# A change to a kernel

A Trainium2 kernel in raw Bass. Each change is traced through the code before it is run; then its result is given, and at the end why.

## The inputs

From the reference program:

~~~python
kernel_name = 'mk_adaln_ffn_d2_seqx_r4_35e4f6'
~~~

The reference program's inputs, by name, type and shape:

~~~text
x: float32 [8, 256, 1024]
itok_B_1_14: int32 [8]
itok_B_1_7: int32 [8]
L0_cond_weight: float32 [16, 1024, 1024]
L0_ffn_gamma: float32 [1024]
L0_ffn_beta: float32 [1024]
L0_ffn_w1: float32 [1024, 1024]
L0_ffn_b1: float32 [1024]
L0_ffn_w3: float32 [1024, 1024]
L0_ffn_b3: float32 [1024]
L1_cond_weight: float32 [1024, 1024]
L1_cond_bias: float32 [1024]
L1_cond_lora_a_weights: float32 [8, 16, 1024]
L1_cond_lora_b_weights: float32 [8, 1024, 16]
L1_cond_scaling_factors: float32 [8]
L1_ffn_W_res: float32 [16, 1024]
L1_ffn_W_pre: float32 [4, 1024]
L1_ffn_W_post: float32 [4, 1024]
L1_ffn_H_res_base: float32 [4, 4]
L1_ffn_H_pre_base: float32 [4]
L1_ffn_H_post_base: float32 [4]
L1_ffn_gate: float32 [1]
L1_ffn_W_branch: float32 [256, 256]
~~~

## The kernel

This version passes the check below. Parts that the changes do not touch are left out, as marked.

~~~python
from contextlib import ExitStack
import concourse.bass as bass
from concourse import mybir
F32 = mybir.dt.float32
F32R = mybir.dt.float32r
BF16 = mybir.dt.bfloat16
I32 = mybir.dt.int32
ALU = mybir.AluOpType
ACT = mybir.ActivationFunctionType
AX = mybir.AxisListType
P = 128
LN_EPS = 1e-5
# ... lines 13 to 18 left out
def adaln_ffn(nc, x_tok, x_tr, cond_w, ids_cond, ids_lora, gamma, beta, w1, b1, w3, b3, base_w, base_w_nat,
              lora_a, lora_bt, lora_b_nat, bias_row, bias_col, scaling, head_w, head_base, gate, branch_w, out):
    NB, _, NTOK, D = x_tok.shape
    KC = D // P
    PAIRS = KC // 2
    S = NTOK * P
    NT = NB * NTOK
    H2 = D // 2
    NA, RANK = lora_bt.shape[0], lora_bt.shape[1]
    NS = 4
    C = D // NS
    NH = head_w.shape[2]
    NR = NS * NS
    LO, LZ = 2 * 32, 3 * 32
    VC = 32
# ... lines 34 to 39 stand in the diff
    y_dram = nc.dram_tensor("y_scratch", (NT, P, D), F32).ap()
    sw_dram = nc.dram_tensor("wscale_scratch", (2, KC, P), F32).ap()
    c_dram = nc.dram_tensor("lorahead_scratch", (NA, RANK, NH), F32).ap()
    cb_dram = nc.dram_tensor("biashead_scratch", (1, NH), F32).ap()
    def wait(eng, sem, n):
        if isinstance(n, int) and n <= 0:
            return
        eng.wait_ge(sem, n)
    with ExitStack() as ctx:
        def sb_in(c, name, shape, dt):
            return c.enter_context(nc.sbuf_tensor(name, shape, dt))
        part_w = ctx.enter_context(ExitStack())
        w_hi = [sb_in(part_w, f"w_hi{i}", [P, 2, D], F32R) for i in range(PAIRS)]
        w_lo = [sb_in(part_w, f"w_lo{i}", [P, 2, D], F32R) for i in range(PAIRS)]
        rest = ctx.enter_context(ExitStack())
        def sb(name, shape, dt):
            return sb_in(rest, name, shape, dt)
        def sem(name):
# ... lines 58 to 64 stand in the diff
        zall = sb("zall", [P, NT, NH], F32)
        hbase = sb("hbase", [P, NH], F32)
        ids = sb("ids", [1, 2, NB], I32)
        gate_c = sb("gate_c", [P, 4], F32)
        round_c = sb("round_c", [P, 2], F32)
# ... lines 70 to 78 stand in the diff
        V_GAMMA, V_BETA, V_SW1, V_B1, V_SW3, V_B3 = range(6)
        hbuf = [sa(f"hbuf{t}", [P, D], F32) for t in range(NTOK)]
        gbuf = [sa(f"gbuf{t}", [P, D], F32) for t in range(NTOK)]
        x1buf = [sa(f"x1buf{t}", [P, D], F32) for t in range(NTOK)]
        xres = sa("xres", [P, NTOK, D], F32)
# ... lines 84 to 91 left out
        ST = len(stage)
# ... lines 93 to 95 left out
        part_a.close()
        estage = sb("estage", [LZ, D + NH], F32)
        es = sb("es", [P, D + NH], F32R)
        e_scale = sb("e_scale", [LZ, 1], F32)
        ls = sb("ls", [P, S], F32R)
# ... lines 101 to 121 stand in the diff
        ka = [sb(f"ka{i}", [P, HG, NS], F32) for i in range(2)]
        kb = [sb(f"kb{i}", [P, HG, NS], F32) for i in range(2)]
        hres = [sb(f"hres{g}", [P, GROUP, NS, NS], F32) for g in range(2)]
# ... lines 125 to 131 stand in the diff
        part_w.close()
        ny = [sb_in(ctx, f"ny{i}", [P, D], F32) for i in range(GROUP)]
        nr = [sb_in(ctx, f"nr{i}", [P, D], F32) for i in range(GROUP)]
        hflat = [h[:, :, :, :].rearrange("p t i j -> p (t i j)") for h in hres]
        vec_ld, ids_ld, ones_set = sem("vec_ld"), sem("ids_ld"), sem("ones_set")
        id_zero, id_set = sem("id_zero"), sem("id_set")
        misc_ld, wb_split, b_set, b_ld = sem("misc_ld"), sem("wb_split"), sem("b_set"), sem("b_ld")
        st_ld = [sem(f"st_ld{i}") for i in range(ST)]
        st_max, st_inv, st_q, st_T, st_ev = sem("st_max"), sem("st_inv"), sem("st_q"), sem("st_T"), sem("st_ev")
# ... lines 141 to 147 stand in the diff
        t3_done, e3_done, m3_done, o3_done = sem("t3_done"), sem("e3_done"), sem("m3_done"), sem("o3_done")
        g_pre, g_act, g_step = sem("g_pre"), sem("g_act"), sem("g_step")
        xr_ld, xb3_done, x1_done = sem("xr_ld"), sem("xb3_done"), sem("x1_done")
        x1_st = [sem(f"x1_st{t}") for t in range(NTOK)]
        x1n_ld = [sem(f"x1n_ld{t}") for t in range(NTOK)]
        xt_done, xh_done, xl_done = sem("xt_done"), sem("xh_done"), sem("xl_done")
        a_ld, a_hi, a_lo, e_ld, e_hi, e_lo = sem("a_ld"), sem("a_hi"), sem("a_lo"), sem("e_ld"), sem("e_hi"), sem("e_lo")
        ll_done, f_done, ls_done = sem("ll_done"), sem("f_done"), sem("ls_done")
        l1_done, lg_done, y_ev, ss_done = sem("l1_done"), sem("lg_done"), sem("y_ev"), sem("ss_done")
        hd_step, hd_sqrt, hd_exp, xp_step = sem("hd_step"), sem("hd_sqrt"), sem("hd_exp"), sem("xp_step")
        xpT_done, xph_done, xpl_done, br_done = sem("xpT_done"), sem("xph_done"), sem("xpl_done"), sem("br_done")
        xrb_ld, rr_done = sem("xrb_ld"), sem("rr_done")
# ... lines 160 to 169 left out
        gate_step, gate_exp = sem("gate_step"), sem("gate_exp")
# ... lines 171 to 180 left out
        @block.sync
        def _(sp):
# ... lines 183 to 200 stand in the diff
                elif m >= ST:
                    sp.wait_ge(v_mm, m - ST + 1 - NW)
                src = (w1, w3, base_w_nat)[m // KC]
                sp.dma_start(stage[m % ST], src[m % KC]).then_inc(st_ld[m % ST], 16)
            def load_xres(s):
                wait(sp, x1_done, NTOK * s)
                sp.dma_start(xres[:, :, :], x_tok[bass.ds(s, 1), :, :, :].rearrange("a p t n -> (a p) t n")).then_inc(xr_ld, 16)
            def store_x1(s, t):
                sp.wait_ge(x1_done, NTOK * s + t + 1)
                sp.dma_start(x1_dram[bass.ds(NTOK * s + t, 1), :, :].rearrange("a p n -> (a p) n"),
                             x1buf[t][:, :]).then_inc(x1_st[t], 16)
# ... lines 212 to 224 left out
            sp.wait_ge(v_mm, KC)
            load_xres(0)
            load_w(2, 0)
            load_w(2, 1)
            sp.wait_ge(c_sb, 2)
# ... lines 230 to 262 stand in the diff
                a = sp.value_load(ids[0:1, 1, bass.ds(b, 1)], min_val=0, max_val=NA - 1)
                wait(sp, a_lo, b)
                sp.dma_start(a_st[:, :, :], lora_a[bass.ds(a, 1), :, :, :].rearrange("a p c r -> (a p) c r")).then_inc(a_ld, 16)
                wait(sp, e_lo, b)
                for r in (0, 32, 64):
                    sp.dma_start(estage[r:r + RANK, 0:D], lora_bt[bass.ds(a, 1), :, :].rearrange("a r n -> (a r) n")).then_inc(e_ld, 16)
                    sp.dma_start(estage[r:r + RANK, D:D + NH], c_dram[bass.ds(a, 1), :, :].rearrange("a r n -> (a r) n")).then_inc(e_ld, 16)
                    sp.dma_start(e_scale[r:r + RANK, :], scaling[bass.ds(a, 1), :].to_broadcast([RANK, 1])).then_inc(e_ld, 16)
            def load_xr(b):
                for t in range(NTOK):
                    wait(sp, r_st[t], 16 * b)
                    sp.dma_start(xr[t][:, :], x1_dram[bass.ds(NTOK * b + t, 1), :, :].rearrange("a p n -> (a p) n")
                                 ).then_inc(xrb_ld, 16)
# ... lines 276 to 285 left out
            def step_b(b, first=False, last=False):
                if not first:
                    store_y(b - 1)
                if not last:
                    for t in range(NTOK):
                        load_x1n(b + 1, t)
                    load_lora(b + 1)
# ... lines 293 to 307 stand in the diff
            def load_mix(j):
                i = j % MIX
                sp.dma_start(my[i], y_dram[j]).then_inc(my_ld[i], 16)
# ... lines 311 to 313 left out
                sp.dma_start(nr[i][:, :], r_dram[GROUP + i]).then_inc(n_ld[i], 16)
# ... lines 315 to 321 stand in the diff
            for i in range(GROUP - NTOK):
# ... lines 323 to 344 left out
            for i in range(MIX):
                sp.wait_ge(o_st[i], GROUP // MIX * 16)
            sp.wait_ge(n_st, 16 * GROUP)
        @block.gpsimd
        def _(pool):
            nc.gpsimd.memset(ident[:, :], 0.0).then_inc(id_zero, 1)
# ... lines 351 to 381 stand in the diff
                                        ALU.subtract).then_inc(a_lo, 1)
            with pool.Fori(0, NB) as b:
# ... lines 384 to 396 stand in the diff
                    act.wait_ge(st_T, 2 * m + h + 1)
                    nc.scalar.activation(wq[:, 4 * h:4 * h + 4, (m % KC) * P:(m % KC + 1) * P],
                                         PS[:, T_BANK + h, :].rearrange("p (c n) -> p c n", c=4),
# ... lines 400 to 409 stand in the diff
                    act.dma_start(w24[:, :, :], head_w).then_inc(misc_ld, 16)
                    act.dma_start(bcol[:, :], bias_col).then_inc(misc_ld, 16)
# ... lines 412 to 421 stand in the diff
                nc.scalar.activation(hbuf[t][:, :].rearrange("p (b n) -> p b n", b=2), PS[:, 2 * t:2 * t + 2, :],
                                     ACT.Copy).then_inc(l0_evac, 1)
            def ln_root(s, t):
                j = NTOK * s + t
                act.wait_ge(ln_step, LN_OPS * j + 4)
                nc.scalar.activation(lnst[:, t, 3:4], lnst[:, t, 2:3], ACT.Sqrt).then_inc(ln_sqrt, 1)
            def quant1(s, t):
                act.wait_ge(ln_step, LN_OPS * (NTOK * s + t + 1))
                nc.scalar.activation(hbuf[t][:, :], hbuf[t][:, :], ACT.Identity, bias=round_c[:, 0:1],
                                     scale=lnst[:, t, 9:10]).then_inc(q1_done, 1)
            def gelu(s, t):
                act.wait_ge(g_pre, NTOK * s + t + 1)
                nc.scalar.activation(gbuf[t][:, :], gbuf[t][:, :], ACT.Gelu).then_inc(g_act, 1)
            def quant2(s, t):
                act.wait_ge(g_step, G_OPS * (NTOK * s + t + 1))
                nc.scalar.activation(gbuf[t][:, :], gbuf[t][:, :], ACT.Identity, bias=round_c[:, 0:1],
                                     scale=q2st[:, t, 2:3]).then_inc(q2_done, 1)
            def evac_T(s, t, which):
# ... lines 440 to 442 left out
                else:
                    act.wait_ge(m1_done, 4 * s + 2 * t + 2)
# ... lines 445 to 449 left out
            evac_l0(0, 0)
# ... lines 451 to 458 stand in the diff
            nc.scalar.activation(csb[:, 0, :], PS[:, 4, 0:NH], ACT.Copy).then_inc(c_sb, 1)
            nc.scalar.activation(csb[0:1, 1, :], PS[0:1, 4, NH:2 * NH], ACT.Copy).then_inc(c_sb, 1)
# ... lines 461 to 506 stand in the diff
                    wait(act, l1_done, 4 * (b - 1) + 2 * t + 2)
                    nc.scalar.activation(xT_hi[:, 4 * h:4 * h + 4, t * P:(t + 1) * P],
                                         PS[:, T_BANK + h, :].rearrange("p (c n) -> p c n", c=4), ACT.Copy).then_inc(xh_done, 1)
            def lora_hi(b):
                act.wait_ge(a_ld, 16 * (b + 1))
                wait(act, ll_done, b)
                nc.scalar.activation(av_hi[:, :, 0:RANK], a_st[:, :, :], ACT.Copy).then_inc(a_hi, 1)
# ... lines 514 to 534 left out
            def head_exp(b):
                act.wait_ge(hd_step, HD_OPS * b + 11)
                nc.scalar.activation(hp[:, :, :, :], sm[:, :, :, :], ACT.Exp).then_inc(hd_exp, 1)
            def evac_xp(b):
                act.wait_ge(xpT_done, b + 1)
# ... lines 540 to 547 stand in the diff
                if not first:
# ... lines 549 to 555 left out
                if not last:
                    evac_xT(b + 1, 1)
                square(b, 1)
                head_root(b)
                head_exp(b)
# ... lines 561 to 568 stand in the diff
                act.wait_ge(sk_step, SK_OPS * g + 3)
                nc.scalar.activation(ska[:, 1], ska[:, 0], ACT.Ln).then_inc(sk_exp, 1)
                act.wait_ge(sk_step, SK_OPS * g + 6)
                nc.scalar.activation(hres[g][:, :, :, :], hres[g][:, :, :, :], ACT.Exp).then_inc(sk_exp, 1)
            step_b(0, first=True)
# ... lines 574 to 607 left out
        @block.tensor
# ... lines 609 to 625 stand in the diff
                for h in range(2):
                    wait(pe, st_ev, 2 * (m - 1) + h + 1)
                    for c in range(4):
                        tr = pe.transpose(PS[:, T_BANK + h, c * P:(c + 1) * P],
# ... lines 630 to 636 stand in the diff
                else:
                    pe.wait_ge(e1_done, 4 * s + 2 + h + 1)
            def o_bank_free(s, t, which, h):
                if t == 1:
                    pe.wait_ge(o1_done if which == 1 else o3_done, 4 * s + h + 1)
                elif which == 1:
                    wait(pe, o3_done, 4 * (s - 1) + 2 + h + 1)
                else:
                    pe.wait_ge(o1_done, 4 * s + 2 + h + 1)
            def transposes(s, t, which):
                q, done, src = (q1_done, t1_done, hbuf) if which == 1 else (q2_done, t3_done, gbuf)
                pe.wait_ge(q, NTOK * s + t + 1)
                for h in range(2):
                    t_bank_free(s, t, which, h)
                    for c in range(4):
                        tr = pe.transpose(PS[:, T_BANK + h, c * P:(c + 1) * P],
                                          src[t][:, (4 * h + c) * P:(4 * h + c + 1) * P], ident[:, :])
                    tr.then_inc(done, 1)
            def product(s, t, which):
                ev, done, wq = (e1_done, m1_done, w1q) if which == 1 else (e3_done, m3_done, w3q)
                pe.wait_ge(ev, 4 * s + 2 * t + 2)
                for h in range(2):
                    o_bank_free(s, t, which, h)
                    for c in range(KC):
                        mm = pe.matmul(PS[:, O_BANK + h, :], qT[t][:, c, :], wq[:, c, h * H2:(h + 1) * H2],
                                       start=(c == 0), stop=(c == KC - 1))
                    mm.then_inc(done, 1)
# ... lines 664 to 670 left out
            for c in range(KC):
                pe.wait_ge(st_ld[c % ST], 16 * ((NW + c) // ST + 1))
                for h in range(2):
                    mm = pe.matmul(PS[0:NH, O_BANK + h, :], w24[:, c, :], stage[c % ST][:, h * H2:(h + 1) * H2],
# ... lines 675 to 677 left out
            for c in range(KC):
                mm = pe.matmul(PS[:, 4, 0:NH], bnat[:, c * P:(c + 1) * P], w24[:, c, :], start=(c == 0), stop=(c == KC - 1))
            mm.then_inc(c_mm, 1)
            for c in range(KC):
                mm = pe.matmul(PS[0:1, 4, NH:2 * NH], bcol[:, c:c + 1], w24[:, c, :], start=(c == 0), stop=(c == KC - 1))
            mm.then_inc(c_mm, 1)
            pe.wait_ge(v_sb, 1)
# ... lines 685 to 725 stand in the diff
                    tr.then_inc(xt_done, 1)
# ... lines 727 to 740 stand in the diff
                        pe.matmul(PS[:, 2 * t + h, :], xx[:, c, t * P:(t + 1) * P],
                                  ws[c // 2][:, c % 2, h * H2:(h + 1) * H2],
                                  start=(c == 0 and xx is xT_hi and ws is w_hi), stop=False)
            def low_rank(b, t, h):
                pe.wait_ge(ls_done, b + 1)
                pe.wait_ge(e_lo, b + 1)
                pe.matmul(PS[:, 2 * t + h, :], ls[:, t * P:(t + 1) * P], es[:, h * H2:(h + 1) * H2],
                          start=False, stop=True).then_inc(l1_done, 1)
            def heads(b):
                wait(pe, xpl_done, b)
                for t in range(NTOK):
                    pe.matmul(PS[:, LG_BANK, t * NH:(t + 1) * NH], fbuf[:, t * P:(t + 1) * P], ident[:, VC:VC + NH],
                              start=True, stop=False)
                    mm = pe.matmul(PS[:, LG_BANK, t * NH:(t + 1) * NH], ls[:, t * P:(t + 1) * P], es[:, D:D + NH],
                                   start=False, stop=True)
                mm.then_inc(lg_done, 1)
# ... lines 757 to 763 left out
            def branch(b):
                pe.wait_ge(wb_split, 2)
                pe.wait_ge(xpl_done, b + 1)
                for t in range(NTOK):
                    for c in range(2):
                        for xx, ws in ((xpT_hi, wb_hi), (xpT_hi, wb_lo), (xpT_lo, wb_hi)):
# ... lines 770 to 778 stand in the diff
                if not first:
                    branch_transposes(b - 1)
                base(b, 0, 1)
                low_rank(b, 0, 0)
                low_rank(b, 0, 1)
# ... lines 784 to 786 left out
                low_rank(b, 1, 0)
                heads(b)
                if not last:
                    x_transposes(b + 1, 0)
                base(b, 1, 1)
# ... lines 792 to 799 stand in the diff
            branch(NB - 1)
            def mix(k):
                if k < GROUP:
                    pe.wait_ge(my_ld[k % MIX], 32 * (k // MIX + 1))
# ... lines 804 to 815 left out
                for q in range(NS):
                    pe.wait_ge(dg_done, NS * k + q + 1)
                    for r in range(NS):
                        mm = pe.matmul(PS[:, b + q // 2, (q % 2) * C:(q % 2 + 1) * C], dg[k % 2][:, q * NS + r, :],
# ... lines 820 to 824 left out
        def _(dve):
# ... lines 826 to 845 left out
            def layer_norm(s, t):
# ... lines 847 to 877 left out
            def finish_w1(s, t):
# ... lines 879 to 895 left out
            def finish_w3(s, t):
                j = NTOK * s + t
                wait(dve, x1_st[t], 16 * s)
                for h in range(2):
                    dve.wait_ge(m3_done, 2 * j + h + 1)
                    nc.vector.scalar_tensor_tensor(out=x1buf[t][:, h * H2:(h + 1) * H2], in0=PS[:, O_BANK + h, :],
                                                   scalar=q2st[:, t, 1:2], in1=vecs[:, V_SW3, h * H2:(h + 1) * H2],
                                                   op0=ALU.mult, op1=ALU.mult).then_inc(o3_done, 1)
                dve.wait_ge(o3_done, 2 * j + 2)
                dve.wait_ge(xb3_done, j + 1)
# ... lines 906 to 932 stand in the diff
                    nc.vector.tensor_tensor(xT_lo[:, 4 * h:4 * h + 4, t * P:(t + 1) * P],
                                            PS[:, T_BANK + h, :].rearrange("p (c n) -> p c n", c=4),
                                            xT_hi[:, 4 * h:4 * h + 4, t * P:(t + 1) * P], ALU.subtract).then_inc(xl_done, 1)
# ... lines 936 to 993 left out
            def distribute(b):
                dve.wait_ge(xrb_ld, 16 * NTOK * (b + 1))
                dve.wait_ge(br_done, b + 1)
                for t in range(NTOK):
                    for r in range(NS):
                        ins = nc.vector.scalar_tensor_tensor(out=xr[t][:, r * C:(r + 1) * C], in0=PS[:, LL_BANK, t * C:(t + 1) * C],
# ... lines 1000 to 1007 stand in the diff
            nc.vector.memset(ls[:, :].bitcast(F32), 0.0).then_inc(b_zero, 1)
# ... lines 1009 to 1027 stand in the diff
                return v.rearrange("p t (o j) -> p t o j", o=1).to_broadcast([P, n, NS, NS])
            chain = [slice(i * HG, (i + 1) * HG) for i in range(2)]
# ... lines 1030 to 1088 left out
            def step_b(b, first=False, last=False, sink=False):
# ... lines 1090 to 1137 left out
def kernel(**inputs):
# ... lines 1139 to 1141 left out
    I = {k: np.asarray(v) for k, v in inputs.items()}
# ... lines 1143 to 1147 left out
    heads = np.concatenate([I["L1_ffn_W_res"], I["L1_ffn_W_pre"], I["L1_ffn_W_post"]])
# ... lines 1149 to 1186 left out
~~~

## The check

Each version is built for the chip and then run in the instruction-level simulator with its race detector on. The run must end, and the outputs must be finite and agree with the reference within bounds. A version can fail by a data race, a semaphore race, a deadlock, NaN or inf, wrong values, a read of memory that it has not written, or a refusal by the build. The simulator fills memory that was never written with NaN and refuses most reads of bytes that still belong to an earlier tile.

## Change 1, to the kernel above

~~~diff
--- before.py
+++ after.py
@@ -34,6 +34,7 @@
     GROUP = NT // 2
     HG = GROUP // 2
     MIX = 4
+    HALF = NB // 2
     BY_DVE = 5
     x1_dram = nc.dram_tensor("x1_scratch", (NT, P, D), F32).ap()
     r_dram = nc.dram_tensor("r_scratch", (NT, P, D), F32).ap()
@@ -58,7 +59,13 @@
             return ctx.enter_context(nc.semaphore(name))
         PS = ctx.enter_context(nc.psum_tensor("PS", [P, 8, H2], F32))
         T_BANK, O_BANK, LL_BANK, LG_BANK = 4, 6, 6, 7
-        w_raw = [sb(f"w_raw{i}", [P, 2, D], F32) for i in range(2)]
+        part_r = ctx.enter_context(ExitStack())
+        w_raw = [sb_in(part_r, f"w_raw{i}", [P, 2, D], F32) for i in range(PAIRS)]
+        part_r.close()
+        xT_hi = sb("xT_hi", [P, KC, S], F32R)
+        xT_lo = sb("xT_lo", [P, KC, S], F32R)
+        x1n = [sb(f"x1n{t}", [P, D], F32) for t in range(NTOK)]
+        y = [sb(f"y{t}", [P, D], F32) for t in range(NTOK)]
         ident = sb("ident", [P, P], F32)
         av_hi = sb("av_hi", [P, KC, P], F32R)
         av_lo = sb("av_lo", [P, KC, P], F32R)
@@ -70,9 +77,7 @@
         part_a = ctx.enter_context(ExitStack())
         def sa(name, shape, dt):
             return sb_in(part_a, name, shape, dt)
-        x_raw = [sa(f"x_raw{i}", [P, 2, S], F32) for i in range(2)]
-        x_hi = [sa(f"x_hi{i}", [P, 2, S], F32R) for i in range(PAIRS)]
-        x_lo = [sa(f"x_lo{i}", [P, 2, S], F32R) for i in range(PAIRS)]
+        x_raw = [sa(f"x_raw{i}", [P, 2, S], F32) for i in range(PAIRS)]
         w1q = sa("w1q", [P, KC, D], BF16)
         w3q = sa("w3q", [P, KC, D], BF16)
         vecs = sa("vecs", [P, 6, D], F32)
@@ -101,21 +106,18 @@
         wbst = sb("wbst", [P, 2, C], F32)
         wb_hi = sb("wb_hi", [P, 2, C], F32R)
         wb_lo = sb("wb_lo", [P, 2, C], F32R)
-        x1n = [sb(f"x1n{t}", [P, D], F32) for t in range(NTOK)]
-        xT_hi = sb("xT_hi", [P, KC, S], F32R)
-        xT_lo = sb("xT_lo", [P, KC, S], F32R)
         fbuf = sb("fbuf", [P, S], F32)
         a_st = sb("a_st", [P, KC, RANK], F32)
-        y = [sb(f"y{t}", [P, D], F32) for t in range(NTOK)]
+        xp = [sb(f"xp{t}", [P, C], F32) for t in range(NTOK)]
+        xpT_hi = sb("xpT_hi", [P, NTOK, 2, P], F32R)
+        xpT_lo = sb("xpT_lo", [P, NTOK, 2, P], F32R)
+        over_w1 = sb("over_w1", [P, 334], F32)
         sq = sb("sq", [P, D], F32)
         xr = [sb(f"xr{t}", [P, D], F32) for t in range(NTOK)]
         hd = sb("hd", [P, 8, NTOK], F32)
         sm = sb("sm", [P, NTOK, 2, NS], F32)
         smr = sb("smr", [P, 3, NTOK * 2], F32)
         hp = sb("hp", [P, NTOK, 2, NS], F32)
-        xp = [sb(f"xp{t}", [P, C], F32) for t in range(NTOK)]
-        xpT_hi = sb("xpT_hi", [P, NTOK, 2, P], F32R)
-        xpT_lo = sb("xpT_lo", [P, NTOK, 2, P], F32R)
         kmat = [sb(f"kmat{i}", [P, HG, NS, NS], F32) for i in range(2)]
         kprod = [sb(f"kprod{i}", [P, HG, NS, NS], F32) for i in range(2)]
         ksum = [sb(f"ksum{i}", [P, HG, NS], F32) for i in range(2)]
@@ -125,7 +127,7 @@
         skz = sb("skz", [P, GROUP, NS, NS], F32)
         ska = sb("ska", [P, 2, GROUP, NS], F32)
         hz = sb("hz", [P, NTOK, NH], F32)
-        my = [w_raw[i // 2][:, i % 2, :] for i in range(MIX)]
+        my = [sb(f"my{i}", [P, D], F32)[:, :] for i in range(MIX)]
         mr = [sb(f"mr{i}", [P, D], F32) for i in range(MIX)]
         dg = [sb(f"dg{i}", [P, NR, P], F32) for i in range(2)]
         rest.close()
@@ -141,7 +143,7 @@
         swst, swld = sem("swst"), sem("swld")
         v_mm, v_sb, v_T, v_hi, v_lo = sem("v_mm"), sem("v_sb"), sem("v_T"), sem("v_hi"), sem("v_lo")
         c_mm, c_sb, c_st = sem("c_mm"), sem("c_sb"), sem("c_st")
-        wld = [sem(f"wld{i}") for i in range(2)]
+        wld = [sem(f"wld{i}") for i in range(PAIRS)]
         whi_done, wlo_done, l0_pair, l0_evac = sem("whi_done"), sem("wlo_done"), sem("l0_pair"), sem("l0_evac")
         ln_step, ln_sqrt, q1_done, q2_done = sem("ln_step"), sem("ln_sqrt"), sem("q1_done"), sem("q2_done")
         t1_done, e1_done, m1_done, o1_done = sem("t1_done"), sem("e1_done"), sem("m1_done"), sem("o1_done")
@@ -183,18 +185,19 @@
             sp.dma_start(ids[0:1, 0, :], ids_cond).then_inc(ids_ld, 16)
             sp.dma_start(ids[0:1, 1, :], ids_lora).then_inc(ids_ld, 16)
             sp.wait_ge(ids_ld, 32)
-            def load_w(s, pr, dyn=True):
-                n = s * PAIRS + pr
-                if dyn:
-                    a = sp.value_load(ids[0:1, 0, bass.ds(s, 1)], min_val=0, max_val=cond_w.shape[0] - 1)
-                wait(sp, wlo_done, n - 1)
-                if dyn:
-                    src = cond_w[bass.ds(a, 1), :, 2 * pr:2 * pr + 2, :].rearrange("a p c n -> (a p) c n")
-                    sp.dma_start(w_raw[pr % 2][:, :, :], src).then_inc(wld[pr % 2], 16)
-                    xs = x_tr[bass.ds(s, 1), :, 2 * pr:2 * pr + 2, :].rearrange("a p c n -> (a p) c n")
-                    sp.dma_start(x_raw[pr % 2][:, :, :], xs).then_inc(wld[pr % 2], 16)
+            def load_w(s, pr):
+                a = sp.value_load(ids[0:1, 0, bass.ds(s, 1)], min_val=0, max_val=cond_w.shape[0] - 1)
+                if s == HALF:
+                    sp.wait_ge(wlo_done, pr + 1)
                 else:
-                    sp.dma_start(w_raw[pr % 2][:, :, :], base_w[:, 2 * pr:2 * pr + 2, :]).then_inc(wld[pr % 2], 16)
+                    wait(sp, l0_pair, (s - 1) * PAIRS + pr + 1)
+                src = cond_w[bass.ds(a, 1), :, 2 * pr:2 * pr + 2, :].rearrange("a p c n -> (a p) c n")
+                sp.dma_start(w_raw[pr][:, :, :], src).then_inc(wld[pr], 16)
+                xs = x_tr[s:s + 1, :, 2 * pr:2 * pr + 2, :].rearrange("a p c n -> (a p) c n")
+                sp.dma_start(x_raw[pr][:, :, :], xs).then_inc(wld[pr], 16)
+            def load_base(pr):
+                sp.wait_ge(l0_pair, (HALF - 1) * PAIRS + pr + 1)
+                sp.dma_start(w_raw[pr][:, :, :], base_w[:, 2 * pr:2 * pr + 2, :]).then_inc(wld[pr], 16)
             def load_stage(m):
                 if m >= ST and m - ST < NW:
                     sp.wait_ge(st_T, 2 * (m - ST + 1))
@@ -230,33 +233,39 @@
             sp.dma_start(c_dram.rearrange("a r n -> (a r) n"), csb[:, 0, :]).then_inc(c_st, 16)
             sp.dma_start(cb_dram, csb[0:1, 1, :]).then_inc(c_st, 16)
             sp.wait_ge(c_st, 32)
-            def step_a(s, stream=True, store=True):
-                if stream:
-                    load_w(s + 1, 0)
-                    load_w(s + 1, 1)
-                if store:
-                    store_x1(s - 2, 0)
-                if stream:
-                    load_w(s + 1, 2)
-                if store:
-                    store_x1(s - 2, 1)
-                if stream:
-                    load_w(s + 1, 3)
-                if store:
-                    load_xres(s - 1)
+            def step_a(s):
+                load_w(s + 1, 0)
+                load_w(s + 1, 1)
+                store_x1(s - 2, 0)
+                load_w(s + 1, 2)
+                store_x1(s - 2, 1)
+                load_w(s + 1, 3)
+                load_xres(s - 1)
+            def step_a_base(s):
+                load_base(0)
+                store_x1(s - 2, 0)
+                load_w(s + 1, 0)
+                load_base(1)
+                store_x1(s - 2, 1)
+                load_w(s + 1, 1)
+                load_base(2)
+                load_xres(s - 1)
+                load_w(s + 1, 2)
+                load_base(3)
+                load_w(s + 1, 3)
             load_w(2, 2)
             load_w(2, 3)
-            with sp.Fori(2, NB - 1) as s:
-                step_a(s)
-            for pr in range(PAIRS):
-                load_w(NB, pr, dyn=False)
-            step_a(NB - 1, stream=False)
-            step_a(NB, stream=False)
-            store_x1(NB - 1, 0)
-            store_x1(NB - 1, 1)
+            for s in range(2, NB - 1):
+                if s + 1 == HALF:
+                    step_a_base(s)
+                else:
+                    step_a(s)
+            store_x1(NB - 3, 0)
+            store_x1(NB - 3, 1)
+            load_xres(NB - 2)
             def load_x1n(b, t):
-                sp.wait_ge(x1_st[t], 16 * NB)
-                wait(sp, xt_done, 4 * (b - 1) + 2 * t + 2)
+                sp.wait_ge(x1_st[t], b * 16 + 16)
+                wait(sp, xt_done, b * 4 + (2 * t - 2))
                 sp.dma_start(x1n[t][:, :], x1_dram[bass.ds(NTOK * b + t, 1), :, :].rearrange("a p n -> (a p) n")
                              ).then_inc(x1n_ld[t], 16)
             def load_lora(b):
@@ -293,15 +302,24 @@
                 if not first:
                     store_r(b - 1)
                 load_xr(b)
+            sp.wait_ge(l0_pair, PAIRS * NB)
             for t in range(NTOK):
                 load_x1n(0, t)
+            store_x1(NB - 2, 0)
+            store_x1(NB - 2, 1)
+            load_xres(NB - 1)
+            for t in range(NTOK):
+                load_x1n(1, t)
             sp.wait_ge(b_set, 1)
             for r in (RANK, 32 + RANK, 64 + RANK):
                 sp.dma_start(estage[r:r + 1, 0:D], bias_row).then_inc(b_ld, 16)
                 sp.dma_start(estage[r:r + 1, D:D + NH], cb_dram).then_inc(b_ld, 16)
             sp.dma_start(wbst[:, :, :], branch_w).then_inc(b_ld, 16)
             load_lora(0)
-            step_b(0, first=True)
+            store_x1(NB - 1, 0)
+            store_x1(NB - 1, 1)
+            load_lora(1)
+            load_xr(0)
             with sp.Fori(1, NB - 1) as b:
                 step_b(b)
             step_b(NB - 1, last=True)
@@ -315,7 +333,7 @@
             for t in range(NTOK):
                 sp.wait_ge(y_st[t], 16 * (NB - 1))
                 sp.wait_ge(r_st[t], 16 * (NB - 1))
-            sp.wait_ge(wlo_done, PAIRS * (NB + 1))
+            sp.wait_ge(wlo_done, PAIRS)
             for j in range(MIX):
                 load_mix(j)
             sp.wait_ge(l1_done, 4 * NB)
@@ -351,31 +369,24 @@
             pool.wait_ge(id_zero, 1)
             nc.gpsimd.affine_select(out=ident[:, :], in_=ident[:, :], compare_op=ALU.not_equal, fill=1.0,
                                     base=0, pattern=[[-1, P]], channel_multiplier=1).then_inc(id_set, 1)
-            def split_lo(s, pr, x=True):
-                n = s * PAIRS + pr
-                pool.wait_ge(whi_done, n + 1)
-                if x:
-                    nc.gpsimd.tensor_tensor(x_lo[pr][:, :, :], x_raw[pr % 2][:, :, :], x_hi[pr][:, :, :], ALU.subtract)
-                nc.gpsimd.tensor_tensor(w_lo[pr][:, :, :], w_raw[pr % 2][:, :, :], w_hi[pr][:, :, :],
+            def split_lo(pr):
+                pool.wait_ge(whi_done, pr + 1)
+                nc.gpsimd.tensor_tensor(w_lo[pr][:, :, :], w_raw[pr][:, :, :], w_hi[pr][:, :, :],
                                         ALU.subtract).then_inc(wlo_done, 1)
             def add_b3(s):
                 pool.wait_ge(xr_ld, 16 * (s + 1))
                 for t in range(NTOK):
                     nc.gpsimd.tensor_tensor(xres[:, t, :], xres[:, t, :], vecs[:, V_B3, :], ALU.add).then_inc(xb3_done, 1)
-            def stream(s, x=True, b3=True):
-                split_lo(s, 0, x)
-                split_lo(s, 1, x)
-                if b3:
-                    add_b3(s - 2)
-                split_lo(s, 2, x)
-                split_lo(s, 3, x)
-            stream(0, b3=False)
-            stream(1, b3=False)
             pool.wait_ge(vec_ld, 16 * 4)
-            with pool.Fori(2, NB) as s:
-                stream(s)
-            stream(NB, x=False)
-            add_b3(NB - 1)
+            for s in range(HALF - 2):
+                add_b3(s)
+            split_lo(0)
+            split_lo(1)
+            add_b3(HALF - 2)
+            split_lo(2)
+            split_lo(3)
+            for s in range(HALF - 1, NB):
+                add_b3(s)
             def lora_lo(b):
                 pool.wait_ge(a_hi, b + 1)
                 nc.gpsimd.tensor_tensor(av_lo[:, :, 0:RANK], a_st[:, :, :], av_hi[:, :, 0:RANK],
@@ -384,13 +395,9 @@
                 lora_lo(b)
         @block.scalar
         def _(act):
-            def split_hi(s, pr, x=True, later=0):
-                n = s * PAIRS + pr
-                act.wait_ge(wld[pr % 2], 32 * (2 * s + pr // 2 + 1) - 16 * later)
-                wait(act, l0_pair, n - PAIRS + 1)
-                if x:
-                    nc.scalar.activation(x_hi[pr][:, :, :], x_raw[pr % 2][:, :, :], ACT.Copy)
-                nc.scalar.activation(w_hi[pr][:, :, :], w_raw[pr % 2][:, :, :], ACT.Copy).then_inc(whi_done, 1)
+            def split_hi(pr):
+                act.wait_ge(wld[pr], 32 * HALF + 16)
+                nc.scalar.activation(w_hi[pr][:, :, :], w_raw[pr][:, :, :], ACT.Copy).then_inc(whi_done, 1)
             def evac_stage(m):
                 wq = (w1q, w3q)[m // KC]
                 for h in range(2):
@@ -400,10 +407,8 @@
                                          ACT.Identity, bias=round_c[:, 1:2]).then_inc(st_ev, 1)
             act.wait_ge(ones_set, 1)
             for pr in range(PAIRS):
-                split_hi(0, pr)
-                if pr < 2:
-                    evac_stage(2 * pr)
-                    evac_stage(2 * pr + 1)
+                evac_stage(2 * pr)
+                evac_stage(2 * pr + 1)
                 if pr == 2:
                     for v, src in ((V_GAMMA, gamma), (V_BETA, beta), (V_B1, b1), (V_B3, b3)):
                         act.dma_start(vecs[:, v, :], src.to_broadcast([P, D])).then_inc(vec_ld, 16)
@@ -412,10 +417,6 @@
                     act.dma_start(hbase[:, :], head_base.to_broadcast([P, NH])).then_inc(misc_ld, 16)
                     act.dma_start(gate_c[:, 0:1], gate.to_broadcast([P, 1])).then_inc(misc_ld, 16)
                     act.dma_start(bnat[:, :], lora_b_nat).then_inc(misc_ld, 16)
-            for pr in range(2):
-                evac_stage(2 * pr + 4)
-                evac_stage(2 * pr + 5)
-                split_hi(1, pr)
             def evac_l0(s, t):
                 act.wait_ge(l0_pair, PAIRS * (s + 1))
                 wait(act, t1_done, 4 * (s - 1) + 2 * t + 2)
@@ -451,8 +452,8 @@
             evac_l0(0, 1)
             for m in range(KC, NW):
                 evac_stage(m)
-                if m in (KC + 1, KC + 3):
-                    split_hi(1, PAIRS - 2 + m // (KC + 2))
+            act.wait_ge(gate_step, 1)
+            nc.scalar.activation(gate_c[:, 2:3], gate_c[:, 1:2], ACT.Exp).then_inc(gate_exp, 1)
             act.wait_ge(v_mm, KC)
             act.wait_ge(c_mm, 2)
             nc.scalar.activation(vsb[0:NH, :].rearrange("p (b n) -> p b n", b=2), PS[0:NH, O_BANK:O_BANK + 2, :], ACT.Copy).then_inc(v_sb, 1)
@@ -461,46 +462,34 @@
             act.wait_ge(v_T, 1)
             act.wait_ge(ones_set, 2)
             nc.scalar.activation(av_hi[:, :, VC:VC + NH], PS[:, 5, 0:KC * NH].rearrange("p (c n) -> p c n", c=KC), ACT.Copy).then_inc(v_hi, 1)
-            def step_a(s, l0=True, w1_=True, w3_=True, stream=True):
-                if w1_:
-                    ln_root(s - 1, 0)
+            def step_a(s, w3_=True):
+                ln_root(s - 1, 0)
                 if w3_:
                     evac_T(s - 2, 0, 3)
-                if stream:
-                    split_hi(s + 1, 0)
-                if w1_:
-                    quant1(s - 1, 0)
-                    ln_root(s - 1, 1)
+                quant1(s - 1, 0)
+                if s == HALF:
+                    split_hi(3)
+                ln_root(s - 1, 1)
                 if w3_:
                     evac_T(s - 2, 1, 3)
-                if stream:
-                    split_hi(s + 1, 1)
-                if w1_:
-                    quant1(s - 1, 1)
-                    evac_T(s - 1, 0, 1)
-                if stream:
-                    split_hi(s + 1, 2)
-                if w1_:
-                    evac_T(s - 1, 1, 1)
-                    gelu(s - 1, 0)
-                if stream:
-                    split_hi(s + 1, 3)
-                if w1_:
-                    quant2(s - 1, 0)
-                if l0:
-                    evac_l0(s, 0)
-                    evac_l0(s, 1)
-                if w1_:
-                    gelu(s - 1, 1)
-                    quant2(s - 1, 1)
+                quant1(s - 1, 1)
+                evac_T(s - 1, 0, 1)
+                if s == HALF - 1:
+                    split_hi(0)
+                evac_T(s - 1, 1, 1)
+                gelu(s - 1, 0)
+                quant2(s - 1, 0)
+                if s == HALF - 1:
+                    split_hi(1)
+                evac_l0(s, 0)
+                evac_l0(s, 1)
+                gelu(s - 1, 1)
+                quant2(s - 1, 1)
+                if s == HALF - 1:
+                    split_hi(2)
             step_a(1, w3_=False)
-            with act.Fori(2, NB - 1) as s:
+            for s in range(2, NB):
                 step_a(s)
-            step_a(NB - 1, stream=False)
-            for pr in range(PAIRS):
-                split_hi(NB, pr, x=False, later=pr // 2 + 1)
-            step_a(NB, l0=False, stream=False)
-            step_a(NB + 1, l0=False, w1_=False, stream=False)
             def evac_xT(b, t):
                 for h in range(2):
                     act.wait_ge(xt_done, 4 * b + 2 * t + h + 1)
@@ -540,8 +529,21 @@
                 wait(act, br_done, b)
                 nc.scalar.activation(xpT_hi[:, :, :, :], PS[:, LG_BANK, :].rearrange("p (t c n) -> p t c n", t=NTOK, c=2),
                                      ACT.Copy).then_inc(xph_done, 1)
+            ln_root(NB - 1, 0)
+            evac_T(NB - 2, 0, 3)
+            evac_T(NB - 2, 1, 3)
+            quant1(NB - 1, 0)
+            evac_xT(0, 0)
+            evac_xT(0, 1)
+            evac_T(NB - 1, 0, 1)
+            ln_root(NB - 1, 1)
+            quant1(NB - 1, 1)
+            evac_T(NB - 1, 1, 1)
             for t in range(NTOK):
-                evac_xT(0, t)
+                gelu(NB - 1, t)
+                quant2(NB - 1, t)
+            for t in range(NTOK):
+                evac_T(NB - 1, t, 3)
             def step_b(b, first=False, last=False):
                 stack_hi(b)
                 evac_ll(b)
@@ -561,8 +563,6 @@
             act.wait_ge(b_ld, 16 * B_LOADS)
             nc.scalar.activation(wb_hi[:, :, :], wbst[:, :, :], ACT.Copy).then_inc(wb_split, 1)
             lora_hi(0)
-            act.wait_ge(gate_step, 1)
-            nc.scalar.activation(gate_c[:, 2:3], gate_c[:, 1:2], ACT.Exp).then_inc(gate_exp, 1)
             def exponentials(g):
                 act.wait_ge(sk_step, SK_OPS * g + 2)
                 nc.scalar.activation(hres[g][:, :, :, :], skz[:, :, :, :], ACT.Exp, scale=INV_TAU).then_inc(sk_exp, 1)
@@ -609,17 +609,15 @@
         def _(pe):
             pe.wait_ge(id_set, 1)
             def l0(s, pr):
-                pe.wait_ge(wlo_done, s * PAIRS + pr + 1)
+                pe.wait_ge(wld[pr], 32 * s + 32 + (16 if s >= HALF else 0))
                 if pr == 0:
                     wait(pe, l0_evac, NTOK * s)
                 for c in range(2):
                     for t in range(NTOK):
-                        for xs, ws in ((x_hi, w_hi), (x_hi, w_lo), (x_lo, w_hi)):
-                            for h in range(2):
-                                mm = pe.matmul(PS[:, 2 * t + h, :], xs[pr][:, c, t * P:(t + 1) * P],
-                                               ws[pr][:, c, h * H2:(h + 1) * H2],
-                                               start=(pr == 0 and c == 0 and xs is x_hi and ws is w_hi),
-                                               stop=(pr == PAIRS - 1 and c == 1 and xs is x_lo))
+                        for h in range(2):
+                            mm = pe.matmul(PS[:, 2 * t + h, :], x_raw[pr][:, c, t * P:(t + 1) * P],
+                                           w_raw[pr][:, c, h * H2:(h + 1) * H2],
+                                           start=(pr == 0 and c == 0), stop=(pr == PAIRS - 1 and c == 1))
                 mm.then_inc(l0_pair, 1)
             def stage_T(m):
                 pe.wait_ge(st_q, m + 1)
@@ -630,7 +628,9 @@
                                           stage[m % ST][:, (4 * h + c) * P:(4 * h + c + 1) * P], ident[:, :])
                     tr.then_inc(st_T, 1)
             def t_bank_free(s, t, which, h):
-                if t == 1:
+                if which == 1 and s == NB - 1 and t == 0:
+                    pe.wait_ge(xl_done, 2 + h + 1)
+                elif t == 1:
                     pe.wait_ge(e1_done if which == 1 else e3_done, 4 * s + h + 1)
                 elif which == 1:
                     wait(pe, e3_done, 4 * (s - 1) + 2 + h + 1)
@@ -685,41 +685,34 @@
             for c in range(KC):
                 tr = pe.transpose(PS[:, 5, c * NH:(c + 1) * NH], vsb[0:NH, c * P:(c + 1) * P], ident[0:NH, 0:NH])
             tr.then_inc(v_T, 1)
-            def step_a(s, l0_=True, w1_=True, w3_=True):
+            def step_a(s, w3_=True):
                 if w3_:
                     transposes(s - 2, 0, 3)
-                if l0_:
-                    l0(s, 0)
+                l0(s, 0)
                 if w3_:
                     product(s - 2, 0, 3)
                     transposes(s - 2, 1, 3)
-                if l0_:
-                    l0(s, 1)
+                l0(s, 1)
                 if w3_:
                     product(s - 2, 1, 3)
-                if w1_:
-                    transposes(s - 1, 0, 1)
-                if l0_:
-                    l0(s, 2)
-                if w1_:
-                    product(s - 1, 0, 1)
-                    transposes(s - 1, 1, 1)
-                if l0_:
-                    l0(s, 3)
-                if w1_:
-                    product(s - 1, 1, 1)
+                transposes(s - 1, 0, 1)
+                l0(s, 2)
+                product(s - 1, 0, 1)
+                transposes(s - 1, 1, 1)
+                l0(s, 3)
+                product(s - 1, 1, 1)
             pe.wait_ge(c_sb, 2)
             pe.wait_ge(v_lo, 1)
             step_a(1, w3_=False)
-            with pe.Fori(2, NB) as s:
+            for s in range(2, NB):
                 step_a(s)
-            step_a(NB, l0_=False)
-            step_a(NB + 1, l0_=False, w1_=False)
             def x_transposes(b, t):
                 pe.wait_ge(x1n_ld[t], 16 * (b + 1))
                 for h in range(2):
-                    n = 4 * b + 2 * t + h
-                    wait(pe, xl_done, n - 1)
+                    if t == 0 and isinstance(b, int) and b < 2:
+                        pe.wait_ge(e3_done, 4 * (NB - 2 + b) + 2 + h + 1)
+                    else:
+                        pe.wait_ge(xl_done, b * 4 + (2 * t + h - 1))
                     for c in range(4):
                         tr = pe.transpose(PS[:, T_BANK + h, c * P:(c + 1) * P],
                                           x1n[t][:, (4 * h + c) * P:(4 * h + c + 1) * P], ident[:, :])
@@ -727,14 +720,20 @@
             def low_and_heads(b):
                 pe.wait_ge(xl_done, 4 * b + 4)
                 pe.wait_ge(a_lo, b + 1)
-                wait(pe, rr_done, NTOK * (b - 1))
+                if isinstance(b, int) and b == 0:
+                    pe.wait_ge(o3_done, 4 * NB)
+                elif not (isinstance(b, int) and b == 1):
+                    pe.wait_ge(rr_done, b * NTOK - NTOK)
                 for i, (a, xx) in enumerate(((av_hi, xT_hi), (av_lo, xT_hi), (av_hi, xT_lo))):
                     for c in range(KC):
                         mm = pe.matmul(PS[:, LL_BANK, 0:S], a[:, c, :], xx[:, c, :],
                                        start=(i == 0 and c == 0), stop=(i == 2 and c == KC - 1))
                 mm.then_inc(ll_done, 1)
             def base(b, t, h):
-                wait(pe, y_ev, 4 * (b - 1) + 2 * t + h + 1)
+                if isinstance(b, int) and b == 0:
+                    pe.wait_ge(l0_evac, NTOK * (NB - 1) + t + 1)
+                else:
+                    pe.wait_ge(y_ev, b * 4 + (2 * t + h - 3))
                 pe.wait_ge(xl_done, 4 * b + 2 * t + 2)
                 for c in range(KC):
                     for xx, ws in ((xT_hi, w_hi), (xT_hi, w_lo), (xT_lo, w_hi)):
@@ -770,9 +769,6 @@
                             mm = pe.matmul(PS[:, LL_BANK, t * C:(t + 1) * C], xx[:, t, c, :], ws[:, c, :],
                                            start=(c == 0 and xx is xpT_hi and ws is wb_hi), stop=(c == 1 and xx is xpT_lo))
                 mm.then_inc(br_done, 1)
-            for t in range(NTOK):
-                x_transposes(0, t)
-            pe.wait_ge(wlo_done, PAIRS * (NB + 1))
             def step_b(b, first=False, last=False):
                 base(b, 0, 0)
                 low_and_heads(b)
@@ -792,8 +788,32 @@
                 low_rank(b, 1, 1)
                 if not last:
                     x_transposes(b + 1, 1)
-            step_b(0, first=True)
-            with pe.Fori(1, NB - 1) as b:
+            for t in range(NTOK):
+                transposes(NB - 2, t, 3)
+                product(NB - 2, t, 3)
+            x_transposes(0, 0)
+            x_transposes(0, 1)
+            pe.wait_ge(wlo_done, PAIRS)
+            base(0, 0, 0)
+            transposes(NB - 1, 0, 1)
+            product(NB - 1, 0, 1)
+            base(0, 0, 1)
+            transposes(NB - 1, 1, 1)
+            product(NB - 1, 1, 1)
+            base(0, 1, 0)
+            base(0, 1, 1)
+            for t in range(NTOK):
+                transposes(NB - 1, t, 3)
+                product(NB - 1, t, 3)
+            low_and_heads(0)
+            for t in range(NTOK):
+                for h in range(2):
+                    low_rank(0, t, h)
+            heads(0)
+            x_transposes(1, 0)
+            x_transposes(1, 1)
+            step_b(1)
+            with pe.Fori(2, NB - 1) as b:
                 step_b(b)
             step_b(NB - 1, last=True)
             branch_transposes(NB - 1)
@@ -906,27 +926,32 @@
                 nc.vector.tensor_tensor(x1buf[t][:, :], x1buf[t][:, :], xres[:, t, :], ALU.add).then_inc(x1_done, 1)
             for m in range(0, NW, 2):
                 quantise_stage(m)
+            dve.wait_ge(misc_ld, 5 * 16)
+            nc.vector.tensor_scalar(gate_c[:, 1:2], gate_c[:, 0:1], -1.0, None, ALU.mult).then_inc(gate_step, 1)
+            dve.wait_ge(gate_exp, 1)
+            nc.vector.tensor_scalar(gate_c[:, 1:2], gate_c[:, 2:3], 1.0, None, ALU.add).then_inc(gate_step, 1)
+            dve.wait_ge(gate_step, 2)
+            nc.vector.reciprocal(gate_c[:, 2:3], gate_c[:, 1:2]).then_inc(gate_step, 1)
+            dve.wait_ge(gate_step, 3)
+            nc.vector.tensor_scalar(gate_c[:, 3:4], gate_c[:, 2:3], -1.0, 1.0, ALU.mult, ALU.add).then_inc(gate_step, 1)
+            dve.wait_ge(gate_step, 4)
             dve.wait_ge(v_hi, 1)
             nc.vector.tensor_tensor(av_lo[:, :, VC:VC + NH], PS[:, 5, 0:KC * NH].rearrange("p (c n) -> p c n", c=KC),
                                     av_hi[:, :, VC:VC + NH], ALU.subtract).then_inc(v_lo, 1)
             dve.wait_ge(vec_ld, 16 * 4)
             dve.wait_ge(swld, 32)
-            def step_a(s, w1_=True, w3_=True):
-                if w1_:
-                    layer_norm(s - 1, 0)
+            def step_a(s, w3_=True):
+                layer_norm(s - 1, 0)
                 if w3_:
                     finish_w3(s - 2, 0)
-                if w1_:
-                    layer_norm(s - 1, 1)
+                layer_norm(s - 1, 1)
                 if w3_:
                     finish_w3(s - 2, 1)
-                if w1_:
-                    finish_w1(s - 1, 0)
-                    finish_w1(s - 1, 1)
+                finish_w1(s - 1, 0)
+                finish_w1(s - 1, 1)
             step_a(1, w3_=False)
-            with dve.Fori(2, NB + 1) as s:
+            for s in range(2, NB):
                 step_a(s)
-            step_a(NB + 1, w1_=False)
             def lo_xT(b, t):
                 for h in range(2):
                     dve.wait_ge(xh_done, 4 * b + 2 * t + h + 1)
@@ -1000,8 +1025,16 @@
                                                              scalar=hp[:, t, 1, r:r + 1], in1=xr[t][:, r * C:(r + 1) * C],
                                                              op0=ALU.mult, op1=ALU.add)
                     ins.then_inc(rr_done, 1)
-            for t in range(NTOK):
-                dve.wait_ge(x1_st[t], 16 * NB)
+            layer_norm(NB - 1, 0)
+            finish_w3(NB - 2, 0)
+            lo_xT(0, 0)
+            finish_w3(NB - 2, 1)
+            lo_xT(0, 1)
+            layer_norm(NB - 1, 1)
+            finish_w1(NB - 1, 0)
+            finish_w1(NB - 1, 1)
+            dve.wait_ge(l0_pair, PAIRS * NB)
+            dve.wait_ge(m1_done, 4 * NB)
             nc.vector.memset(estage[:, :], 0.0)
             nc.vector.memset(e_scale[:, :], 1.0)
             nc.vector.memset(es[:, :].bitcast(F32), 0.0)
@@ -1009,19 +1042,10 @@
             dve.wait_ge(b_zero, 1)
             nc.vector.memset(ls[0:32, :].bitcast(F32), 1.0)
             nc.vector.memset(ls[32:64, :].bitcast(F32), 1.0).then_inc(b_set, 1)
-            for t in range(NTOK):
-                lo_xT(0, t)
+            finish_w3(NB - 1, 0)
+            finish_w3(NB - 1, 1)
             dve.wait_ge(wb_split, 1)
             nc.vector.tensor_tensor(wb_lo[:, :, :], wbst[:, :, :], wb_hi[:, :, :], ALU.subtract).then_inc(wb_split, 1)
-            dve.wait_ge(misc_ld, 5 * 16)
-            nc.vector.tensor_scalar(gate_c[:, 1:2], gate_c[:, 0:1], -1.0, None, ALU.mult).then_inc(gate_step, 1)
-            dve.wait_ge(gate_exp, 1)
-            nc.vector.tensor_scalar(gate_c[:, 1:2], gate_c[:, 2:3], 1.0, None, ALU.add).then_inc(gate_step, 1)
-            dve.wait_ge(gate_step, 2)
-            nc.vector.reciprocal(gate_c[:, 2:3], gate_c[:, 1:2]).then_inc(gate_step, 1)
-            dve.wait_ge(gate_step, 3)
-            nc.vector.tensor_scalar(gate_c[:, 3:4], gate_c[:, 2:3], -1.0, 1.0, ALU.mult, ALU.add).then_inc(gate_step, 1)
-            dve.wait_ge(gate_step, 4)
             def rows(v, n):
                 return v.rearrange("p t (i o) -> p t i o", o=1).to_broadcast([P, n, NS, NS])
             def cols(v, n):
~~~

### Trace

1. The diff in order.
 - Adds `HALF = NB // 2`.
 - `w_raw` grows to PAIRS buffers in `part_r`, closed at once; `xT_hi`, `xT_lo`, `x1n` and `y` are allocated over them.
 - `x_raw` grows to PAIRS; `x_hi` and `x_lo` go.
 - `xp` and `xpT_*` move up and the pad `over_w1` appears; `my` gets its own buffers; `wld` becomes four semaphores.
 - SP: new `load_w`, `load_base`, `step_a_base`, unrolled loop, reordered tail.
 - Pool: `split_lo` only for the base weights, inside the `add_b3` sequence.
 - ACT: `split_hi` only at s = HALF-1 and HALF; gate Exp earlier; new tail.
 - PE: `l0` on F32 operands; new bank waits; new tail mixing `base(0, ...)` with the last FFN sample.
 - DVE: gate earlier, new tail, memsets moved.

2. `l0` operands. `x_raw` and `w_raw` are both F32, and the output is a 512-column F32 bank, which the Trainium skill's PSUM page allows. `start=(pr == 0 and c == 0)` is true once for each (t, h), so each of banks 0 to 3 gets one opening matmul. `stop` falls on pr=3, c=1. One fp32 product replaces three split products, so precision does not drop.

3. `wld[pr]` counts. Sample s adds 32; `load_base` adds 16 after `l0_pair` reaches `(HALF - 1) * PAIRS + pr + 1`. With HALF=4 as an example, `l0(3,0)` waits 128; base then brings 144, which `split_hi(0)` awaits as `32 * HALF + 16`; `l0(4,0)` waits 160+16=176. Can a later DMA fill an earlier count? `load_w(HALF, pr)` waits `wlo_done` pr+1, so base has been read first. Other samples wait on the previous sample's `l0_pair`. Every phase is closed before the next starts.

4. Handover at HALF, for a cycle. SP: base(0), store_x1(HALF-3,0), w(HALF,0), base(1), store, w(HALF,1), base(2), `load_xres(HALF-2)`, w(HALF,2), base(3), w(HALF,3).
 - ACT `split_hi(0)` follows `evac_T(HALF-2,0,1)`, which needs only PE work before `l0(HALF-1,2)`, whose input was already loaded.
 - `split_hi(1)` follows `quant2(HALF-2,0)`, fed by the product after `l0(HALF-1,2)`.
 - Pool's `add_b3(HALF-2)` precedes `split_lo(2)`; its xres load is issued before `load_w(HALF,2)`.
 - `split_hi(3)` in step HALF needs `evac_T(HALF-2,0,3)`, whose transposes precede `l0(HALF,0)`, and DVE's layer norm of HALF-1.
 No edge returns to a blocked queue.

5. The first trips. `load_w(0,*)` computes a count <= 0 and skips its wait. `load_w(2,0)` waits `l0_pair` 5, from PE's `step_a(1)`, behind `c_sb` and `v_lo`; those come from ACT and DVE, neither waiting on SP's later `c_dram` stores. The initial interleaving of stage and `l0(0,*)` is left out, so no finding rests on it. ACT still evacuates stages 0 to 7 in order, and the gate's Exp follows DVE's first gate step, which needs only the five `misc_ld` DMAs already issued by ACT.

6. Overlay on `w_raw`. With D=1024, S=256, each `w_raw` is 8192 bytes, 32768 in all. `xT_hi` 8192, `xT_lo` 8192, `x1n` 2*4096 and `y` 2*4096 also make 32768. First writer: SP's `x1n` load after `sp.wait_ge(l0_pair, PAIRS * NB)`. `xT_*` follow through `x1n_ld` and `xt_done`; `y` follows `l1_done`. Pool's reads of `w_raw` ended before sample HALF was loaded. The old bytes are dead by then.

7. Overlay on `part_a`. `estage`, `es` and `ls` lie over `x_raw` and `w1q`. DVE waits `l0_pair` PAIRS*NB and `m1_done` 4*NB before the memsets; SP writes `estage`, `wbst` and `a_st` after `b_set`. `xr` may cover `w3q`, but `load_xr(0)` comes after `store_x1(NB-1,1)`, hence after all w3 products. `sq` needs `y` of sample 0, also after `finish_w3(NB-1)`, because `low_and_heads(0)` waits `o3_done` 4*NB. The removed wait on `x1_st` 16*NB guarded stores out of `x1buf`; later overlays come after SP's `load_x1n(NB-1)` with that same count and its chain to PE and DVE.

8. PSUM T banks in the tail. `x_transposes(0,0)` waits `e3_done` 4(NB-2)+2+h+1, the evacuation of (NB-2,1). `x_transposes(0,1)` waits `xl_done` 1 and 2. `transposes(NB-1,0,1)` waits 3 and 4. `x_transposes(1,0)` waits `e3_done` 4(NB-1)+3+h, and `x_transposes(1,1)` waits `xl_done` 5 and 6; `x_transposes(2,0)` waits 7 and 8. Each names the last reader of the bank.

9. Banks 0 to 3, 6 and 7. `base(0,t,h)` waits `l0_evac` NTOK*(NB-1)+t+1, so ACT has emptied them. Banks 6 and 7 pass from FFN to `low_and_heads(0)` and `heads(0)` through `o3_done` 4*NB. For b=1 the old `rr_done` count was 0, so dropping it changes nothing.

10. Tail cycle test. DVE's `lo_xT(0,0)` needs PE past `product(NB-2,1,3)`, which needs `o3_done` from `finish_w3(NB-2,0)`, just before it on DVE. ACT's `evac_T(NB-1,0,1)` needs `xl_done` 4 from `lo_xT(0,1)`, earlier than DVE's `layer_norm(NB-1,1)`, which waits on ACT's later `ln_root`. `finish_w1(NB-1,0)` needs the gelu after `evac_T(NB-1,1,1)`; that transpose needs only `quant1` and `e1_done`. `finish_w3(NB-1)` needs `store_x1(NB-2)` and `load_xres(NB-1)`, which SP issues before waiting on `b_set`. All progress.

11. `x1_st[t]` shared by successive stores: can a partial later increment satisfy 16*(b+1)? `finish_w3(s,t)` waits `x1_st[t]` 16*s before rewriting `x1buf`, so store s is issued after store s-1 landed. The DMA page of the Trainium skill warns about two in flight; here only one is.

12. Space. After `part_a` closes: +16 KiB for `w_raw`, -32 KiB moved, +16 KiB `my`, +1336 bytes pad. During `part_a`: +16 -16 +4 KiB. The total cannot be formed from the printed lines. Unrolling also multiplies `value_load` calls, whose register cost is not stated.

13. Forecast: a pass. The riskiest access is `x1n`, `xT_*` and `y` over `w_raw`, closed by `sp.wait_ge(l0_pair, PAIRS * NB)`. The residual risk is a build refusal over space or registers, or a stall in the unseen opening.

Verdict before the run: it passes the check (chance of passing: 77 in 100).

### Result

The version passed the check. It also gave the right result on a Trainium2 chip.

## Why change 1 passed

A near version deadlocked:

~~~text
DeadlockException: Deadlock detected!
simulate(): machine quiescent with 30 timeline(s) still parked — deadlock:
  core 0 I-1039: parked on SemWait { wait: SyncWait { sync_type: semaphore, id: 151, ant_name: Some("xr_ld"), wait_mode: sem_ge_imm, wait_value: Some(48), wait_reg: None }, receive_overhead_ns: 35 }
  core 0 I-1272: parked on SemWait { wait: SyncWait { sync_type: semaphore, id: 129, ant_name: Some("wld1"), wait_mode: sem_ge_imm, wait_value: Some(144), wait_reg: None }, receive_overhead_ns: 8 }
[cut]
~~~

From that version to this one:

~~~diff
--- before.py
+++ after.py
@@ -379,8 +379,11 @@
                     nc.gpsimd.tensor_tensor(xres[:, t, :], xres[:, t, :], vecs[:, V_B3, :], ALU.add).then_inc(xb3_done, 1)
             pool.wait_ge(vec_ld, 16 * 4)
-            for s in range(HALF - 1):
+            for s in range(HALF - 2):
                 add_b3(s)
-            for pr in range(PAIRS):
-                split_lo(pr)
+            split_lo(0)
+            split_lo(1)
+            add_b3(HALF - 2)
+            split_lo(2)
+            split_lo(3)
             for s in range(HALF - 1, NB):
                 add_b3(s)
~~~

The easiest place to break was the handover in `step_a_base`. SP issues `load_w(s + 1, 0)` and `load_w(s + 1, 1)` before `load_xres(s - 1)`. There `s + 1 == HALF`, so these loads wait for `wlo_done` 1 and 2, which only Pool's `split_lo` raises. The line that holds is `add_b3(HALF - 2)`, placed after `split_lo(1)` and before `split_lo(2)`.

The near version ran `for s in range(HALF - 1):` before any split. Its message gives HALF = 4: `wld1` 144 is `32 * HALF + 16`, and `xr_ld` 48 is `16 * (s + 1)` for s = 2. Pool therefore stood in `add_b3(2)`. The third `xres` load sat on SP behind `load_w(4, 0)`, likely parked on `wlo_done` 1 (that line is not in the shown part of the message). `split_lo(0)` was behind Pool's own wait, which closes the cycle. ACT's `split_hi(1)` is a victim: `load_base(1)` also sits behind `load_w(4, 0)`.

In this version `load_w(4, 1)` gets its 2, `load_xres(2)` is issued, and only from `load_w(4, 2)` on does SP need `split_lo(2)`. The rule comes from the code: each engine's queue is in order, so Pool must run `split_lo(0)` and `split_lo(1)` before it waits for the third `xres` load.

The trace in hindsight. The forecast was right. Step 4 decided it: it has `add_b3(HALF-2)` before `split_lo(2)` and its load before `load_w(HALF,2)`. It did not write out the other half, that `wlo_done` 1 and 2 must come before that load.

Step 7 gives a false reason: "also after `finish_w3(NB-1)`, because `low_and_heads(0)` waits `o3_done` 4*NB". `o3_done` reaches 4*NB at the last PSUM read, before `finish_w3` waits on `xb3_done` and adds `xres`; that count does not show the function ended.

Step 7's "may cover `w3q`" is a guess about layout, and the opening in step 5 and the space in step 12 rest on lines left out. The pass settles the space, register and opening doubts; the chip run gave the right result too.

To carry over. When a preload is threaded into a running stream, list each queue's order at the handover and check that every load another engine waits for is issued ahead of any load that waits on that engine's later work.
